# A change to a kernel

A Trainium2 kernel in raw Bass. Each change is traced through the code before it is run; then its result is given, and at the end why.

## The inputs

From the reference program:

~~~python
kernel_name = 'mk_flamingo_gated_d4_seqx_r8_7a48c4'
~~~

The reference program's inputs, by name, type and shape:

~~~text
x: float32 [8, 128, 128]
ctx_1024: float32 [8, 77, 128]
mask_Bx1xS2_ik0: int32 [8, 1, 77]
mask_Bx1xSxS2_ik1: int32 [8, 1, 128, 77]
g_xattn: float32 [4]
g_ffn: float32 [4]
L0_xattn_Wu: float32 [128, 32]
L0_xattn_Wv: float32 [128, 32]
L0_ffn_gate_w: float32 [8, 128]
L0_ffn_wg: float32 [8, 128, 176]
L0_ffn_wu: float32 [8, 128, 176]
L0_ffn_wd: float32 [8, 176, 128]
L0_ffn_swg: float32 [128, 352]
L0_ffn_swu: float32 [128, 352]
L0_ffn_swd: float32 [352, 128]
L1_xattn_Wq: float32 [128, 128]
L1_xattn_bq: float32 [128]
L1_ffn_ln_g: float32 [128]
L1_ffn_ln_b: float32 [128]
L1_ffn_router_w: float32 [128, 8]
L1_ffn_up_W: float32 [8, 128, 512]
L1_ffn_up_b: float32 [8, 512]
L1_ffn_down_W: float32 [8, 512, 128]
L1_ffn_down_b: float32 [8, 128]
L1_ffn_spec0_W: float32 [2, 512, 512]
L1_ffn_spec0_b: float32 [2, 512]
L1_ffn_ln0_g: float32 [2, 512]
L1_ffn_ln0_b: float32 [2, 512]
L1_ffn_spec1a_W: float32 [2, 512, 256]
L1_ffn_spec1a_b: float32 [2, 256]
L1_ffn_spec1b_W: float32 [2, 256, 512]
L1_ffn_spec1b_b: float32 [2, 512]
L1_ffn_ln1_g: float32 [2, 512]
L1_ffn_ln1_b: float32 [2, 512]
L1_ffn_spec2_W: float32 [2, 512, 512]
L1_ffn_spec2_b: float32 [2, 512]
L2_xattn_W: float32 [128, 256]
L2_xattn_b: float32 [128]
L2_ffn_w_gate: float32 [352, 128]
L2_ffn_w_up: float32 [352, 128]
L2_ffn_w_down: float32 [128, 352]
L3_xattn_Wq: float32 [8, 8]
L3_xattn_Wk: float32 [8, 8]
L3_xattn_Wv: float32 [8, 8]
L3_xattn_Wo: float32 [128, 128]
L3_xattn_bo: float32 [128]
L3_ffn_router_w: float32 [128, 8]
L3_ffn_router_b: float32 [8]
L3_ffn_w1: float32 [8, 128, 512]
L3_ffn_b1: float32 [8, 512]
L3_ffn_w2: float32 [8, 512, 128]
L3_ffn_b2: float32 [8, 128]
~~~

## The kernel

This version passes the check below. Parts that the changes do not touch are left out, as marked.

~~~python
import numpy as np
import concourse.bass as bass
from concourse import mybir
from contextlib import ExitStack
B, S, D = 8, 128, 128
T = B * S
KC = 77
NH, DK = 16, 8
R0 = 32
E = 8
HALF = 512
TH = HALF // S
I0 = 176
F1, F2 = 512, 256
F3 = 512
I2 = 352
QB = 16
EPS = 1e-5
MASKED = -1.0e30
RAWCOLS, WCOLS = 3072, 6144
E0P = 5
U0COLS = 4 * I0 + 3 * D
RING = (0, 1, 2, 3, 6, 7)
HELD = ("o_copy", "o_sum", "o_turn", "o_up", "o_scale", "z_copy", "z_low", "z_turn", "x_last", "x_gate", "y_copy", "y_back", "y_sum", "y_stats", "y_scale", "x_turn", "x_copy", "q_up", "q_copy",
        "late_scale", "late_stats", "late_norm")
JOBS = ("up", "spec0", "spec1a", "spec1b", "spec2", "turn", "wgt", "spread")
def weave(*lists):
    out = []
    for n in range(max(len(x) + i for i, x in enumerate(lists))):
        for i, x in enumerate(lists):
            if 0 <= n - i < len(x):
                out.append(x[n - i])
    return out
# ... lines 34 to 36 left out
    def area(unit, kind, base, cols, rows=128):
        raw = at["raw"] if at["raw"] + cols <= RAWCOLS else 0
        at["raw"] = raw + cols
        areas.append(dict(unit=unit, kind=kind, base=base, cols=cols, rows=rows, raw=raw, n=len(areas)))
# ... lines 41 to 59 left out
    def piece(kind, layer, e, h, i, **more):
        unit = {0: 0, 1: E0P, 3: E0P + E}[layer] + e
        return dict(kind=kind, layer=layer, e=e, h=h, i=i, unit=unit, **more)
    def strips(unit, kinds=None):
        out = []
        for a in areas:
            if a["unit"] == unit and (kinds is None or a["kind"] in kinds):
                n = -(-a["cols"] // HALF)
                for k in range(n):
                    c0, c1 = a["cols"] * k // n, a["cols"] * (k + 1) // n
                    out.append(dict(kind="split", layer=None, unit=unit, area=a, c0=c0, c1=c1, last=k == n - 1))
        return out
    def group(kind, layer, e, h, n, **more):
        return [piece(kind, layer, e, h, i, **more) for i in range(n)]
# ... lines 74 to 77 left out
    def dealt(items, more, per):
        out = []
        for s in items:
            out.append(s)
            out += more[:per]
            more = more[per:]
        return out, more
    order = {0: [], 1: [], 3: []}
    before = {0: strips(0), 1: strips(E0P), 3: strips(E0P + E) + strips(E0P + E + 1) + strips(E0P + E + 2) + strips(E0P + E + 3)}
# ... lines 87 to 113 left out
    def down_of(layer, e, h, buf):
        g = group("down", layer, e, h, 4, buf=buf)
        turned = [piece("wgt", layer, e, k, 0) for k in range(2)]
        spread = lambda h: [piece("spread", layer, e, h, 0)]
        if e == 0 and h == 0:
            return g
        if e == 0:
            return g + turned + spread(0) + spread(1)
        return g[:3] + spread(h) + g[3:]
# ... lines 123 to 188 left out
    def up3(n):
        a = group("up", 3, *x[n], 4, buf=n % 4)
        for m in a:
            m["hi"] = "act" if m["i"] % 2 == 0 or n in (0, 3, 4) else "dve"
        return a
    def down3(n):
        g = group("down", 3, *x[n], 4, buf=n % 4)
        return g[:3] + [piece("spread", 3, *x[n], 0)] + g[3:] if n >= 2 else g
# ... lines 197 to 270 left out
def program(nc, a, out):
    fp32, fp32r = mybir.dt.float32, mybir.dt.float32r
    bf16, i32, u32 = mybir.dt.bfloat16, mybir.dt.int32, mybir.dt.uint32
    ALU, ACT, AX = mybir.AluOpType, mybir.ActivationFunctionType, mybir.AxisListType
    BEFORE, ORDER, READERS, AREAS = plan()
    NRING = len(RING)
    LAST0, LAST1, LAST3 = ORDER[0][-1], ORDER[1][-1], ORDER[3][-1]
    def group(ring, g):
        return ring[:, (g % 4) * GH * KC:(g % 4 + 1) * GH * KC]
# ... lines 280 to 297 left out
    def area_loads(r):
        if r["unit"] >= E0P and r["kind"] == "inner" and (r["unit"] - E0P) % 4 == 1:
            g = (r["unit"] - E0P) // 4
            return [(0, 4 * F2, a["L1_ffn_spec1a_W"][g].rearrange("(c p) f -> p c f", p=128)),
                    (4 * F2, 2 * F1, a["L1_ffn_spec1b_W"][g].rearrange("(c p) f -> p c f", p=128))]
        return [(0, r["cols"], area_source(r))]
    def area_of(unit, kind):
        return next(r for r in AREAS if r["unit"] == unit and r["kind"] == kind)
    def hidden_ready(unit, h, kinds, i):
        return max(s["hid"] for layer in ORDER for s in ORDER[layer]
                   if s["kind"] in kinds and s["unit"] == unit and s["h"] == h and s["i"] == i)
    ctx = ExitStack()
    with ctx:
        def sb(name, shape, dt=fp32):
            return ctx.enter_context(nc.sbuf_tensor(name, shape, dt))
        def sem(name):
            return ctx.enter_context(nc.semaphore(name))
        X = sb("X", [128, B, D])
        XN = sb("XN", [128, B, D])
        XT = sb("XT", [128, T])
# ... lines 318 to 320 left out
        CTX = sb("CTX", [KC, B, D])
        CT = sb("CT", [128, B * KC])
        V1 = sb("V1", [KC, B, NH * (DK + 1)])
        RAW = sb("RAW", [128, RAWCOLS])
        WH = sb("WH", [128, WCOLS], fp32r)
        WL = sb("WL", [128, WCOLS], fp32r)
# ... lines 327 to 332 left out
        def over(name, i, shape):
            return nc.alloc_sbuf_tensor_at(name, shape, fp32, offset=hidden_at + i * hidden_bytes)
        G = sb("G", [128, 4, HALF])
        turned_at = nc.sbuf_base
        SN = sb("SN", [128, 2, 4 * HALF])
        XM = nc.alloc_sbuf_tensor_at("XM", [128, B, D], fp32, offset=turned_at + 4 * 2 * NH * KC)
        WGS = nc.alloc_sbuf_tensor_at("WGS", [128, B, 3 * 32], bf16, offset=ctx_at + 4 * 10 * B * E)
        WGT = sb("WGT", [3 * 32, T], bf16)
        PICK = sb("PICK", [3 * 32, E], bf16)
        BDK = nc.alloc_sbuf_tensor_at("BDK", [128, B, GH * KC], fp32, offset=turned_at)
        HID = [(H1h[:, 0, :], H1l[:, 0, :]), (H1h[:, 1, :], H1l[:, 1, :]),
               (H2h[:, 0, :], H2l[:, 0, :]), (H2h[:, 1, :], H2l[:, 1, :])]
        ATT = over("ATT", 0, [128, 8 * HALF])
        ATT3 = over("ATT3", 1, [128, 8 * HALF])
        ATT2 = over("ATT2", 2, [128, 8 * HALF])
        QT = [ATT[:, 3 * HALF:4 * HALF], ATT[:, 7 * HALF:8 * HALF]]
        SUB = ATT[:, 0:NH * KC]
        PB = ATT[:, 4 * HALF:4 * HALF + NH * KC]
        PT = ATT2[0:KC, 0:NH * S]
        ON = ATT2[:, 2048:3072]
        ONT = over("ATT4", 3, [128, 8 * HALF])[:, 2048:3072]
        K3T = ATT3[:, 2048:2048 + B * KC]
        OT = ATT3[:, 3072:4096]
        U0T = ATT2[0:R0, 2048:2048 + T]
        VP0 = ATT3[0:R0, 0:B * KC]
        CR = G[0:B, 0, 0:D]
        QA = ATT[:, 0:T]
        QC = ATT[:, 1024:2048]
        QD = ATT[:, 2048:3072]
        XQ = ATT2[:, 0:T]
        HG = ATT2[:, 1024:1024 + 2 * I2]
        HQ = ATT[:, 3072:3072 + 2 * I2]
        HQT = ATT3[:, 0:2 * 3 * S]
        ident = sb("ident", [128, 128])
        identb = sb("identb", [128, 128], bf16)
        ones = sb("ones", [1, 128])
        onesr = sb("onesr", [33, 128], fp32r)
        HM = sb("HM", [128, NH])
        HG4 = sb("HG4", [128, GH])
        REV = sb("REV", [128, B, E])
        TG = sb("TG", [128, 8])
        GB = sb("GB", [128, 8])
# ... lines 375 to 379 left out
        LNG = sb("LNG", [128, 2])
# ... lines 381 to 385 left out
        ROW = over("ROW", 3, [33, 4 * F1])
# ... lines 387 to 389 left out
        B2A = sb("B2A", [1, D])
# ... lines 391 to 393 left out
        WQK = sb("WQK", [128, 3 * DK])
        BD3 = G[:, 1, 0:3 * D].rearrange("p (m d) -> p m d", m=3)
        WO3 = sb("WO3", [128, D])
        BO3 = sb("BO3", [1, D])
# ... lines 398 to 401 left out
        MI = nc.alloc_sbuf_tensor_at("MI", [128, B * KC], i32, offset=hidden_at + hidden_bytes + 4 * 2752)
        MB1 = sb("MB1", [128, B * KC], bf16)
        MB3 = nc.alloc_sbuf_tensor_at("MB3", [128, B * KC], bf16, offset=ctx_at + 4 * 10 * B * E)
        ANY = sb("ANY", [128, B])
        CS = sb("CS", [128, B])
        ST = sb("ST", [128, B, 6])
        MV = sb("MV", [128, B, 2])
        VE = sb("VE", [128, B])
        RSTD = sb("RSTD", [128, B])
        NM = sb("NM", [128, B])
        NMR = sb("NMR", [128, B])
        MHALF = sb("MHALF", [128, B])
        MX = sb("MX", [128, NH])
        RC = sb("RC", [128, NH])
        RT = nc.alloc_sbuf_tensor_at("RT", [128, 10, B * E], fp32, offset=ctx_at)
        WB = XN[:, :, :].rearrange("p b d -> p (b d)")
        YW = nc.alloc_sbuf_tensor_at("YW", [128, T], fp32, offset=ctx_at)
        RM = sb("RM", [128, 4, B])
        WG = sb("WG", [128, B * E])
        QS = sb("QS", [128, 2, 64])
        PS = [ctx.enter_context(nc.psum_tensor(f"PS{i}", [128, HALF], fp32)) for i in range(8)]
# ... lines 423 to 430 left out
        var_ready, rstd_ready, xn_ready = sem("var_ready"), sem("rstd_ready"), sem("xn_ready")
# ... lines 432 to 436 left out
        a0_pt, a0_ptc, a0_o = sem("a0_pt"), sem("a0_ptc"), sem("a0_o")
        q_full, q_ready = sem("q_full"), sem("q_ready")
        v1_ready, k3_full, k3_ready, v3_full, v3_ready = (sem("v1_ready"), sem("k3_full"), sem("k3_ready"),
                                                          sem("v3_full"), sem("v3_ready"))
        bd3_ready = sem("bd3_ready")
        bdk_ready, s_full, sub_done, exp_done = sem("bdk_ready"), sem("s_full"), sem("sub_done"), sem("exp_done")
        pt_full, pt_act, pt_dve, o_full, o_done = sem("pt_full"), sem("pt_act"), sem("pt_dve"), sem("o_full"), sem("o_done")
        heads_ready = sem("heads_ready")
        ot_ready, back_full = sem("ot_ready"), sem("back_full")
        ont_full, ont_ready, wo_full = sem("ont_full"), sem("ont_ready"), sem("wo_full")
        max_done = sem("max_done")
        cs_ready, cr_full, cr_ready, a2_full = sem("cs_ready"), sem("cr_full"), sem("cr_ready"), sem("a2_full")
        logit_full, dif_ready, gate_exp = sem("logit_full"), sem("dif_ready"), sem("gate_exp")
        wg_ready, wgs_ready = sem("wg_ready"), sem("wgs_ready")
        hi_done, lo_done = sem("hi_done"), sem("lo_done")
        y0_full, y0_copied, y_turned = sem("y0_full"), sem("y0_copied"), sem("y_turned")
        y_added, x_done = sem("y_added"), sem("x_done")
        act_high = sem("act_high")
        ring_full, act_freed, dve_freed = sem("ring_full"), sem("act_freed"), sem("dve_freed")
# ... lines 456 to 463 left out
        SCORE_BANK, SCORE_AFTER = {0: [], B: []}, {0: [], B: []}
        for first in (0, B):
# ... lines 466 to 472 left out
        def down_bank(layer, d):
            return PS[4 + (d + (layer == 3)) % 2]
        def copied_out(g):
            return (pt_dve, g // NG + 1) if g % NG == NG - 1 else (pt_act, (NG - 1) * (g // NG) + g % NG + 1)
        def unit_used(eng, unit):
            if unit < E0P:
                eng.wait_ge(y0_full, 2)
            else:
                eng.wait_ge(down_full, max(s["down"] for layer in (1, 3) for s in ORDER[layer]
                                           if s["kind"] == "down" and s["unit"] == unit))
        def reader(j):
            name, n = READERS[j]
            return {"act": act_freed, "dve": dve_freed, "split": split_done}[name], n
        def ring_bank(layer, j):
            return PS[RING[(j - ORDER[layer][0]["job"]) % NRING]]
        def weights(r, c0, c1, rows=None):
            rows = r["rows"] if rows is None else rows
            return WH[0:rows, r["base"] + c0:r["base"] + c1], WL[0:rows, r["base"] + c0:r["base"] + c1]
        FIRST = [
# ... lines 492 to 496 left out
        SMALL = [
# ... lines 498 to 508 left out
        ROWS = []
# ... lines 510 to 518 left out
        SMALL_IN = 16 * len(SMALL)
# ... lines 520 to 553 left out
        def _(pool):
            steps = [0]
            def step(ins):
                steps[0] += 1
                ins.then_inc(pool_step, 1)
                pool.wait_ge(pool_step, steps[0])
            g = nc.gpsimd
            step(g.memset(ident[:, :], 0.0))
            g.affine_select(out=ident[:, :], in_=ident[:, :], compare_op=ALU.not_equal, fill=1.0, base=0,
                            pattern=[[-1, 128]], channel_multiplier=1).then_inc(pool_const, 1)
            g.memset(ones[:, :], 1.0).then_inc(pool_const, 1)
            g.memset(onesr[:, :].bitcast(fp32), 1.0).then_inc(pool_const, 1)
            step(g.memset(HM[:, :], 1.0))
# ... lines 567 to 573 left out
            last.then_inc(pool_const, 1)
            pool.wait_ge(pool_const, 6)
            def rstd(*steps):
                for k in steps:
                    h = NORM_HALF[k]
                    c = slice(TH * h, TH * h + TH)
                    pool.wait_ge(var_ready, k + 1)
                    if k >= 2:
                        pool.wait_ge(xn_ready, TH * (k - 1))
                    step(g.tensor_tensor(RSTD[:, c], VE[:, c], MHALF[:, c], ALU.pow))
                    g.tensor_tensor(NMR[:, c], NM[:, c], RSTD[:, c], ALU.mult).then_inc(rstd_ready, 1)
            def low_part(s):
                r = s["area"]
                pool.wait_ge(hi_done, s["strip"])
                hi, lo = weights(r, s["c0"], s["c1"])
                g.tensor_tensor(lo, RAW[0:r["rows"], r["raw"] + s["c0"]:r["raw"] + s["c1"]], hi.bitcast(fp32),
                                ALU.subtract).then_inc(lo_done, 1)
            def mixture(layer):
                for s in ORDER[layer]:
                    if s["kind"] == "split":
                        low_part(s)
                    elif s["kind"] in ("spec0", "spec1b"):
                        i = TH * s["h"] + s["i"]
                        pool.wait_ge(tvar_ready, s["norm"])
                        g.tensor_tensor(RSTD[:, i:i + 1], VE[:, i:i + 1], MHALF[:, 0:1], ALU.pow).then_inc(trstd_ready, 1)
                    elif s["kind"] == "weigh" and 0 < s["e"] < E - 1:
                        d = s["d"]
                        pool.wait_ge(down_free, d)
                        y = XT[:, s["h"] * HALF:(s["h"] + 1) * HALF]
                        if s["add"] > 1:
                            pool.wait_ge(y_added, s["add"] - 1)
                        g.tensor_tensor(y, y, YW[:, (d % 2) * HALF:(d % 2 + 1) * HALF], ALU.add).then_inc(y_added, 1)
            def prepare(layer):
                for s in BEFORE[layer]:
                    low_part(s)
            def head_keys(layer, kt, some):
                if layer == 1 and 0 in some:
                    pool.wait_ge(heads_ready, 1)
                for b in some:
                    keys = kt[:, b * KC:(b + 1) * KC].rearrange("p (o k) -> p o k", o=1)
                    heads = HG4[:, :].rearrange("p (h o) -> p h o", o=1)
                    g.tensor_tensor(BDK[:, b, :].rearrange("p (h k) -> p h k", h=GH),
                                    keys.to_broadcast([128, GH, KC]), heads.to_broadcast([128, GH, KC]),
                                    ALU.mult).then_inc(bdk_ready, 1)
            rstd(0, 1)
            step(g.memset(PICK[:, :], 0.0))
# ... lines 620 to 623 left out
            g.memset(ROWr[:, :].bitcast(fp32), 0.0).then_inc(rowr_zero, 1)
            pool.wait_ge(in_ctx, 16)
            step(g.memset(V1[:, :, :], 1.0))
            g.tensor_copy(V1[:, :, :].rearrange("k b (h d) -> k b h d", h=NH)[:, :, :, 0:DK],
                          CTX[:, :, :].rearrange("k b (h d) -> k b h d", h=NH)).then_inc(v1_ready, 1)
            rstd(2, 3)
            mixture(0)
            pool.wait_ge(ct_ready, 2)
            rstd(4)
            pool.wait_ge(split_done, LAST0["hid"])
            head_keys(1, CT, range(2))
            rstd(5)
            head_keys(1, CT, range(2, B))
            for k in range(4):
                pool.wait_ge(row_high, k + 1)
                pool.wait_ge(bdk_ready, B)
                if k:
                    pool.wait_ge(row_ready, k)
                c = slice(k * F1, (k + 1) * F1)
                g.tensor_tensor(ROWr[32:33, c], ROW[32:33, c], ROWr[32:33, c].bitcast(fp32),
                                ALU.subtract).then_inc(row_ready, 1)
            pool.wait_ge(row_ready, 4)
            prepare(1)
            rstd(6)
            rstd(7, 8, 9)
            mixture(1)
            pool.wait_ge(k3_ready, 2)
            head_keys(3, K3T, range(2))
            rstd(10, 11)
            head_keys(3, K3T, range(2, 5))
            rstd(12, 13, 14, 15)
            head_keys(3, K3T, range(5, B))
            for b in range(2, B):
                for s in BEFORE[3][3 * b - 6:3 * b - 3]:
                    low_part(s)
            for s in BEFORE[3][3 * B - 6:]:
                low_part(s)
            rstd(16, 17)
            mixture(3)
        @block.scalar
        def _(act):
            s = nc.scalar
            for dst, src in FIRST:
                act.dma_start(dst, src).then_inc(in_first, 16)
            def copy(o, i):
                return s.activation(o, i, ACT.Copy)
            def high_part(s_):
                r = s_["area"]
                if s_["strip"] == r["first"]:
                    act.wait_ge(loaded[r["n"]], 16 * len(area_loads(r)))
                    if r["after_unit"] is not None:
                        unit_used(act, r["after_unit"])
                hi, _ = weights(r, s_["c0"], s_["c1"])
                copy(hi, RAW[0:r["rows"], r["raw"] + s_["c0"]:r["raw"] + s_["c1"]]).then_inc(hi_done, 1)
            def scaled(n, h, src, dst):
                act.wait_ge(rstd_ready, NORM_STEP[n, h] + 1)
                for t in range(TH * h, TH * h + TH):
                    s.activation(dst[:, t, :], src[:, t, :], ACT.Identity, scale=RSTD[:, t:t + 1],
                                 bias=NMR[:, t:t + 1]).then_inc(xn_ready, 1)
            def turned(k, split=False, affine=False, halves=range(2), bank=None):
                for h in halves:
                    full = PS[6 + h] if bank is None else bank
                    act.wait_ge(xnt_full, 2 * k + h + 1)
                    c = slice(h * HALF, (h + 1) * HALF)
                    for d, ready in ((XT[:, c], xt_ready), (XTh[:, c], xth_ready))[0:1 + split]:
                        if affine:
                            last = s.activation(d, full[:, :], ACT.Identity, scale=LNG[:, 0:1], bias=LNG[:, 1:2])
                        else:
                            last = copy(d, full[:, :])
                        last.then_inc(ready, 1)
            def y0_out(h):
                act.wait_ge(y0_full, h + 1)
                copy(XT[:, h * HALF:(h + 1) * HALF], PS[4 + h][:, :]).then_inc(y0_copied, 1)
            def queries(h, bank):
                act.wait_ge(in_small, SMALL_IN)
                act.wait_ge(q_full, h + 1)
                s.activation(QT[h], bank[:, :], ACT.Identity, bias=BQ1[:, 0:1]).then_inc(q_ready, 1)
# ... lines 701 to 816 left out
            def bias_row(k):
                act.wait_ge(in_rows, 16 * len(ROWS))
                act.wait_ge(rowr_zero, 1)
                c = slice(k * F1, (k + 1) * F1)
                copy(ROWr[0:1, c], ROW[0:1, c])
                copy(ROWr[32:33, c], ROW[32:33, c]).then_inc(row_high, 1)
            def heads_turned(h, bank=PS[5]):
                act.wait_ge(ont_full, h + 1)
                copy(ONT[:, h * HALF:(h + 1) * HALF], bank[:, :]).then_inc(ont_ready, 1)
# ... lines 826 to 849 left out
            def gate(n):
                act.wait_ge(dif_ready, n + 1)
                s.activation(RT[:, 1, :], RT[:, 0, :], ACT.Exp).then_inc(gate_exp, 1)
# ... lines 853 to 882 left out
            def silu(p):
                for t in (2 * p, 2 * p + 1):
                    m = t % 2
                    act.wait_ge(f2_up, t + 1)
                    if p >= 1:
                        act.wait_ge(f2_used, t - 1)
                    s.activation(HG[:, m * I2:(m + 1) * I2], PS[2 * m][:, 0:I2], ACT.Silu).then_inc(f2_silu, 1)
# ... lines 890 to 908 left out
        def _(dve):
            v = nc.vector
            steps = [0]
            def step(ins):
                steps[0] += 1
                ins.then_inc(dve_step, 1)
            def settle():
                dve.wait_ge(dve_step, steps[0])
            def now(ins):
                step(ins)
                settle()
            def tg(i):
                return TG[:, i:i + 1]
            def moments(h, src):
                for t in range(TH * h, TH * h + TH):
                    step(v.bn_stats(ST[:, t, :], src[:, t, :]))
            def variances(n, h):
                settle()
                for t in range(TH * h, TH * h + TH):
                    step(v.bn_aggr(MV[:, t, :], ST[:, t, :]))
                settle()
                c = slice(TH * h, TH * h + TH)
                step(v.tensor_scalar(NM[:, c], MV[:, c, 0], -1.0, None, ALU.mult))
                v.tensor_scalar(VE[:, c], MV[:, c, 1], EPS, None, ALU.add).then_inc(var_ready, 1)
                settle()
            def stats(n, h, src):
                moments(h, src)
                variances(n, h)
            def norm(n, src, arrive=None):
                for h in range(2):
                    if arrive:
                        arrive(h)
                    stats(n, h, src)
            def low_of_xt(n, halves=range(2)):
                for h in halves:
                    dve.wait_ge(xth_ready, 2 * n + h + 1)
                    c = slice(h * HALF, (h + 1) * HALF)
                    v.tensor_tensor(XTl[:, c], XT[:, c], XTh[:, c].bitcast(fp32), ALU.subtract).then_inc(xtl_ready, 1)
            def per_token(m, row):
                return m[:, row, :].rearrange("p (t o) -> p t o", o=1).to_broadcast([128, B, E])
# ... lines 949 to 1013 left out
            def mixture(n, layer):
# ... lines 1015 to 1034 left out
                def tile_stats(s):
                    i = TH * s["h"] + s["i"]
                    bank = ring_bank(layer, s["job"])
                    dve.wait_ge(ring_full, s["job"] + 1)
                    now(v.bn_stats(ST[:, i, :], bank[:, :]))
                    now(v.bn_aggr(MV[:, i, :], ST[:, i, :]))
                    v.tensor_scalar(VE[:, i:i + 1], MV[:, i, 1:2], EPS, None, ALU.add).then_inc(tvar_ready, 1)
                def tile_scale(s):
                    i = TH * s["h"] + s["i"]
                    bank = ring_bank(layer, s["job"])
                    dve.wait_ge(trstd_ready, s["norm"])
                    v.tensor_scalar(SN[:, s["h"], s["i"] * F1:(s["i"] + 1) * F1], bank[:, :], MV[:, i, 0:1],
                                    RSTD[:, i:i + 1], ALU.subtract, ALU.mult).then_inc(dve_freed, 1)
                for s in ORDER[layer]:
                    kind, i, j = s["kind"], s.get("i"), s["job"]
# ... lines 1050 to 1106 left out
                    elif kind == "late_stats":
                        dve.wait_ge(xn_ready, TH * (NORM_STEP[3, 1] + 1))
                        stats(4, 1, XN)
                    elif kind == "late_norm":
# ... lines 1111 to 1113 left out
            def stream(h):
                return X[:, TH * h:TH * h + TH, :].rearrange("p b d -> p (b d)")
            def y0_summed(h, bank):
                dve.wait_ge(y_turned, h + 1)
                now(v.tensor_tensor(stream(h), bank[:, :], stream(h), ALU.add))
            def second_half_normed(i):
                if i == 2:
                    y0_summed(1, PS[5])
                elif i == 3:
                    moments(1, X)
                elif i == 4:
                    variances(2, 1)
            def summed(n):
                def arrive(h):
                    dve.wait_ge(y_turned, 2 * n + h + 1)
                    now(v.tensor_tensor(stream(h), PS[6 + h][:, :], stream(h), ALU.add))
                return arrive
            def gated(full, bank, gain):
                def arrive(h):
                    dve.wait_ge(full, h + 1)
                    now(v.scalar_tensor_tensor(stream(h), PS[bank + h][:, :], gain, stream(h), ALU.mult, ALU.add))
                return arrive
            def projection_added(h):
                dve.wait_ge(wo_full, h + 1)
                now(v.scalar_tensor_tensor(stream(h), PS[5][:, :], tg(3), stream(h), ALU.mult, ALU.add))
            def projected_half(i):
                if i == 28:
                    projection_added(0)
                elif i == 29:
                    moments(0, X)
                elif i == 30:
                    variances(8, 0)
                elif i == B * NG + 2:
                    low_of_xt(2, (0,))
            def stream_plus_norm(h):
                xn = XN[:, TH * h:TH * h + TH, :].rearrange("p b d -> p (b d)")
                return v.scalar_tensor_tensor(stream(h), xn, tg(5), stream(h), ALU.mult, ALU.add)
            def first_half_normed(i):
                if i == 1:
                    moments(0, X)
                elif i == 2:
                    variances(3, 0)
                elif i == 6:
                    dve.wait_ge(xn_ready, TH * (NORM_STEP[3, 0] + 1))
                    moments(0, XN)
                elif i == 7:
                    variances(4, 0)
                elif i == 10:
                    step(stream_plus_norm(0))
            def attention(first, layer):
                g0 = first * NG
                def bank(g):
                    return PS[SCORE_BANK[first][g - g0]][:, 0:GH * KC].rearrange("p (h k) -> p h k", h=GH)
                def peak(g):
                    dve.wait_ge(s_full, g + 1)
                    v.tensor_reduce(MX[:, (g % 4) * GH:(g % 4 + 1) * GH], bank(g), AX.X, ALU.max).then_inc(max_done, 1)
                def below(g):
                    dve.wait_ge(max_done, g + 1)
                    if g - g0 >= 4:
                        dve.wait_ge(exp_done, g - 3)
                    top = MX[:, (g % 4) * GH:(g % 4 + 1) * GH].rearrange("p (h o) -> p h o", o=1)
                    v.tensor_tensor(group(SUB, g).rearrange("p (h k) -> p h k", h=GH), bank(g),
                                    top.to_broadcast([128, GH, KC]), ALU.subtract).then_inc(sub_done, 1)
                def evacuate(g):
                    dve.wait_ge(pt_full, g + 1)
                    v.tensor_copy(PT[:, (g % 4) * HALF:(g % 4 + 1) * HALF], PS[3 + g % 2][0:KC, :]).then_inc(pt_dve, 1)
                def weighted(b):
# ... lines 1181 to 1192 left out
                    else:
                        v.tensor_tensor(ON[:, t * D:(t + 1) * D].rearrange("p (h d) -> p h d", h=NH), o[:, :, 0:DK],
                                        rc, ALU.mult).then_inc(o_done, 1)
                for i in range(B * NG + WEIGH_LAG):
                    if i < B * NG:
# ... lines 1198 to 1237 left out
            def quantise(src, n, parts=128, scratch=None):
                for k in range(8):
                    quantise_step(k, src, n, parts, scratch)
            def scaled_back(dst, n, parts=128, scratch=None):
                nb = n // QB
                p = slice(0, parts)
                blk = lambda x: x.rearrange("p (b k) -> p b k", k=QB)
                m = (scratch or (QA, QC))[0][p, 0:n]
                scale = QS[p, 0, 0:nb].rearrange("p (b o) -> p b o", o=1).to_broadcast([parts, nb, QB])
                return v.tensor_tensor(blk(dst), blk(m), scale, ALU.mult)
            def quantise_weights(i, step):
                if i == 0 and step == 0:
                    now(v.tensor_reduce(CS[:, :], CT[:, :].rearrange("p (b k) -> p b k", b=B), AX.X, ALU.add))
                    v.tensor_scalar(CS[:, :], CS[:, :], 1.0 / KC, None, ALU.mult).then_inc(cs_ready, 1)
                    dve.wait_ge(in_w2, 16 * len(LAYER2))
                if i == 0 and step == 0:
# ... lines 1254 to 1282 left out
            now(v.tensor_scalar(ANY[:, :], ANY[:, :], tg(1), None, ALU.mult))
            v.tensor_scalar(MB1[:, :], MI[:, :], 0.0, MASKED, ALU.is_equal, ALU.mult).then_inc(const_copied, 1)
            dve.wait_ge(const_copied, 2)
            for i in range(2):
# ... lines 1287 to 1296 left out
            def weighted_values(h):
                dve.wait_ge(a0_o, h + 1)
                for t in range(TH):
                    b = TH * h + t
                    step(v.scalar_tensor_tensor(X[:, b, :], PS[h][:, t * D:(t + 1) * D], RC[:, b:b + 1], X[:, b, :],
                                                ALU.mult, ALU.add))
                settle()
            norm(1, X, weighted_values)
            low_of_xt(0, (0,))
            mixture(0, 0)
            attention(0, 1)
            stats(3, 1, X)
            mixture(1, 1)
            summed(1)(0)
            stats(5, 0, X)
            summed(1)(1)
            stats(5, 1, X)
            dve.wait_ge(mask3_in, 16)
            now(v.tensor_scalar(MB3[:, :], MI[:, :], 0.0, MASKED, ALU.is_equal, ALU.mult))
            norm(6, X, gated(a2_full, 0, tg(2)))
            for h in range(2):
                dve.wait_ge(xn_ready, 6 * B + TH * (h + 1))
                quantise(XN[:, TH * h:TH * h + TH, :].rearrange("p b d -> p (b d)"), HALF)
                scaled_back(XQ[:, h * HALF:(h + 1) * HALF], HALF).then_inc(xq_ready, 1)
                dve.wait_ge(xq_ready, h + 1)
            def down_added(p):
                dve.wait_ge(f2_down, 2 * p + 2)
                for t in (2 * p, 2 * p + 1):
                    v.scalar_tensor_tensor(X[:, t, :], PS[6 + t % 2][:, 0:D], tg(6), X[:, t, :],
                                           ALU.mult, ALU.add).then_inc(f2_added, 1)
                dve.wait_ge(f2_added, 2 * p + 2)
            for p in range(B // 2):
                for t in (2 * p, 2 * p + 1):
                    dve.wait_ge(f2_silu, t + 1)
                    m = t % 2
                    v.tensor_tensor(QD[:, m * I2:(m + 1) * I2], HG[:, m * I2:(m + 1) * I2], PS[2 * m + 1][:, 0:I2],
                                    ALU.mult).then_inc(f2_used, 1)
                dve.wait_ge(f2_used, 2 * p + 2)
                quantise(QD[:, 0:2 * I2], 2 * I2)
# ... lines 1336 to 1349 left out
        def _(pe):
            t_ = nc.tensor
            def mm(o, l, r, start=True, stop=True):
                return t_.matmul(o, l, r, start=start, stop=stop)
            def mm3(o, l, r, start, stop):
                mm(o, l[0], r[0], start, False)
                mm(o, l[0], r[1], False, False)
                return mm(o, l[1], r[0], False, stop)
            def keep_clock(n, bank=PS[5]):
                for _ in range(n):
                    mm(bank[:, :], identb[:, :], MB1[:, 0:HALF])
            def turn(k, src, ready, halves=range(2), bank=None):
                for h in halves:
                    full = PS[6 + h] if bank is None else bank
                    for t in range(TH):
                        i = TH * h + t
                        ready(i)
                        last = t_.transpose(full[:, t * S:(t + 1) * S], src(i), ident[:, :])
                    last.then_inc(xnt_full, 1)
            def y0_back(h, bank):
                pe.wait_ge(y0_copied, h + 1)
                for t in range(TH):
                    at = h * HALF + t * S
                    last = t_.transpose(bank[:, t * D:(t + 1) * D], XT[:, at:at + S], ident[:, :])
                last.then_inc(y_turned, 1)
            def queries(h, bank):
                pe.wait_ge(in_small, SMALL_IN)
                pe.wait_ge(xt_ready, 4 + h + 1)
                mm(bank[:, :], WQ1[:, :], XT[:, h * HALF:(h + 1) * HALF]).then_inc(q_full, 1)
            def normed(n, buf):
                return lambda i: buf[:, i, :], lambda i: pe.wait_ge(xn_ready, TH * NORM_STEP[n, i // TH] + i % TH + 1)
            def logits(n, w, k, bank=PS[4]):
                for t in range(B):
                    if t % TH == 0:
                        pe.wait_ge(xt_ready, 2 * k + t // TH + 1)
                    last = mm(bank[:, t * E:(t + 1) * E], XT[:, t * S:(t + 1) * S], w)
                last.then_inc(logit_full, 1)
            def mixture(n, layer, first_xtl, part=slice(None)):
                start = ORDER[layer][0]["job"]
                def ring(j):
                    if j >= start + NRING:
                        pe.wait_ge(*reader(j - NRING))
                    elif RING[j - start] < 6:
                        if layer == 3:
                            pe.wait_ge(sub_done, 2 * B * NG)
                    else:
                        if layer == 0:
                            pe.wait_ge(xth_ready, first_xtl + 1)
                        else:
                            pe.wait_ge(o_done, (B if layer == 1 else 2 * B) + RING[j - start] - 7)
                    return ring_bank(layer, j)
                for s in ORDER[layer][part]:
# ... lines 1402 to 1432 left out
                    def cols(pair, c0, n, p=128):
                        return tuple(m[0:p, c0:c0 + n] for m in pair)
                    def use(kind):
                        r = area_of(u, kind)
                        if i == 0:
                            pe.wait_ge(lo_done, r["ready"])
                        return r
# ... lines 1440 to 1467 left out
                    elif kind == "up":
                        w = weights(use("up"), i * 128, (i + 1) * 128)
                        pe.wait_ge(xtl_ready, first_xtl + h + 1)
                        mm3(ring(j)[:, :], w, x, True, True).then_inc(ring_full, 1)
                    elif kind in ("spec1a", "spec2"):
                        width = F2 if kind == "spec1a" else F1
# ... lines 1474 to 1540 left out
            def turn_back(n, halves=range(2)):
                for b in [TH * h + t for h in halves for t in range(TH)]:
                    if b % TH == 0:
                        pe.wait_ge(y_added, (LAST1 if n == 1 else LAST3)["add"] - 1 + b // TH)
                    last = t_.transpose(PS[6 + b // TH][:, (b % TH) * D:(b % TH + 1) * D], XT[:, b * S:(b + 1) * S], ident[:, :])
                    if b % TH == TH - 1:
                        last.then_inc(y_turned, 1)
            def attention(first, mb):
                g0 = first * NG
                def score_bank(g):
                    return PS[SCORE_BANK[first][g - g0]][:, 0:GH * KC]
                def products(g):
                    b, t = g // NG, g // NG - first
                    if g % NG == 0:
                        pe.wait_ge(bdk_ready, b + 1)
                    if SCORE_AFTER[first][g - g0] is not None:
                        pe.wait_ge(sub_done, g0 + SCORE_AFTER[first][g - g0] + 1)
                    if not first and g - g0 == PAIRS[0]:
                        pe.wait_ge(q_ready, 2)
                    if not first and g % NG == 0 and t % TH == 0:
                        pe.wait_ge(q_ready, t // TH + 1)
                    r = slice((g % NG) * GH * DK, (g % NG + 1) * GH * DK)
                    mm(score_bank(g), QT[t // TH][r, (t % TH) * S:(t % TH + 1) * S], BDK[r, t, :], True, False)
                def masked(g):
                    t = g // NG - first
                    mask = mb[:, t * KC:(t + 1) * KC].rearrange("p (o k) -> p o k", o=1).to_broadcast([128, GH, KC])
                    mm(score_bank(g).rearrange("p (h k) -> p h k", h=GH), identb[:, :], mask, False, True).then_inc(s_full, 1)
                def scores(i):
                    some = (i,) if not paired(first, i) else (i, i + 1) if i % 2 == 0 else ()
                    for k in some:
                        products(g0 + k)
                    for k in some:
                        masked(g0 + k)
                def due(i, lag):
                    issued = lambda j: j - lag if not paired(first, j) or j % 2 == 0 else j - 1 - lag
                    return [k for k in range(issued(i - 1) + 1, issued(i) + 1) if 0 <= k < B * NG]
                def transposes(g):
                    pe.wait_ge(exp_done, g + 1)
                    if g - g0 >= 2:
                        pe.wait_ge(*copied_out(g - 2))
                    for m in range(GH):
                        last = t_.transpose(PS[3 + g % 2][0:KC, m * S:(m + 1) * S],
                                            group(PB, g)[:, m * KC:(m + 1) * KC], ident[:, :])
                    last.then_inc(pt_full, 1)
# ... lines 1585 to 1597 left out
                def values_back(b):
                    pe.wait_ge(ot_ready, b + 1)
                    for k in range(NG):
                        at = (b % 2) * HALF + k * S
                        last = t_.transpose(PS[6 + b % 2][:, k * GH * DV:(k + 1) * GH * DV], OT[:, at:at + S], ident[:, :])
                    last.then_inc(back_full, 1)
                for i in range(B * NG + BACK_LAG):
                    if not first:
                        second_half(i)
                    if i < B * NG:
                        scores(i)
                    if i < TURN_LAG:
                        keep_clock(3, PS[7])
                    if not first and i == B * NG + 1:
                        pe.wait_ge(sub_done, g0 + B * NG - 3)
                        keep_clock(6, PS[SCORE_BANK[first][B * NG - 4]])
                    for k in due(i, TURN_LAG):
                        transposes(g0 + k)
                    for k in due(i, VALUE_LAG):
                        values(g0 + k)
                    b = first + (i - BACK_LAG) // NG
                    if b >= first and (i - BACK_LAG) % NG == NG - 1:
                        values_back(b)
                    if first:
                        first_half(i)
            def first_half(i):
                if i == 25:
                    pe.wait_ge(sub_done, B * NG + PAIRS[B])
                    heads_turned(0)
                elif i == 27:
                    projected(0)
                elif i == B * NG:
                    turn(7, *normed(8, XN), halves=(0,), bank=PS[5])
                elif i in (B * NG + 2, B * NG + 3):
                    pe.wait_ge(sub_done, 2 * B * NG)
                    keep_clock(2, PS[1])
                elif i in DRAIN:
                    mixture(2, 3, 4, DRAIN[i])
            def second_half(i):
                if i == 1:
                    y0_back(1, PS[5])
                elif i == 9:
                    turn(2, *normed(2, XN), halves=(1,), bank=PS[5])
                elif i == 12:
                    queries(1, PS[5])
                elif i == B * NG + 3:
                    turn(3, *normed(4, XM), halves=(0,), bank=PS[5])
            def heads_turned(h, bank=PS[5]):
                pe.wait_ge(o_done, B + TH * (h + 1))
                for t in range(TH):
                    b = TH * h + t
                    last = t_.transpose(bank[:, t * S:(t + 1) * S], ON[:, b * D:(b + 1) * D], ident[:, :])
                last.then_inc(ont_full, 1)
            def projected(h):
                out3 = lambda t: PS[5][:, t * D:(t + 1) * D]
                pe.wait_ge(ont_ready, h + 1)
                for t in range(TH):
                    mm(out3(t), ones[:, :], BO3[:, :], t == 0, False)
                for t in range(TH):
                    b = TH * h + t
                    last = mm(out3(t), ONT[:, b * S:(b + 1) * S], WO3[:, :], False, t == TH - 1)
                last.then_inc(wo_full, 1)
            pe.wait_ge(pool_const, 6)
            pe.wait_ge(in_ctx, 16)
            for b in range(B):
                last = t_.transpose(PS[4 + b // 4][:, (b % 4) * KC:(b % 4 + 1) * KC], CTX[:, b, :], ident[0:KC, 0:KC])
                if b % 4 == 3:
                    last.then_inc(ctxt_full, 1)
            for i in range(2):
                turn(0, *normed(0, XN), halves=(i,))
                pe.wait_ge(ct_ready, i + 1)
                if i == 0:
                    pe.wait_ge(in_first, 16 * len(FIRST))
                mm(PS[2 + i][0:R0, 0:4 * KC], Wv[:, :], CT[:, i * 4 * KC:(i + 1) * 4 * KC]).then_inc(a0_up, 1)
            for i in range(2):
                pe.wait_ge(xt_ready, i + 1)
                mm(PS[i][0:R0, :], Wu[:, :], XT[:, i * HALF:(i + 1) * HALF]).then_inc(a0_up, 1)
            pe.wait_ge(const_copied, 2)
            pe.wait_ge(a0_upc, 2)
# ... lines 1677 to 1698 left out
            pe.wait_ge(v1_ready, 1)
            attention(0, MB1)
            mixture(1, 1, 2)
            pe.wait_ge(act_freed, LAST1["act"])
            pe.wait_ge(split_done, LAST1["hid"])
            turn_back(1, (0,))
            pe.wait_ge(cs_ready, 1)
            pe.wait_ge(in_w2, 16 * len(LAYER2))
            mm(PS[1][0:B, 0:D], CS[:, :], W2A[:, D:2 * D], True, False)
            mm(PS[1][0:B, 0:D], ones[:, 0:B], B2A[:, :], False, True).then_inc(cr_full, 1)
            out2 = lambda t: PS[t // TH][:, (t % TH) * D:(t % TH + 1) * D]
            def context_part(h):
                for t in range(TH * h, TH * h + TH):
                    mm(out2(t), ident[0:B, t:t + 1].to_broadcast([B, S]), CR, t % TH == 0, False)
            def stream_part(h):
                pe.wait_ge(xt_ready, 8 + h + 1)
                for t in range(TH * h, TH * h + TH):
                    last = mm(out2(t), XT[:, t * S:(t + 1) * S], W2A[:, 0:D], False, t % TH == TH - 1)
                last.then_inc(a2_full, 1)
            pe.wait_ge(bd3_ready, 1)
            for i in range(2):
                mm(PS[2 + i][:, 0:4 * KC], BD3[:, 1, :], CT[:, i * 4 * KC:(i + 1) * 4 * KC]).then_inc(k3_full, 1)
            turn_back(1, (1,))
            pe.wait_ge(cr_ready, 1)
            context_part(0)
            keep_clock(7)
            turn(4, *normed(5, XN), halves=(0,))
            context_part(1)
            keep_clock(2)
            stream_part(0)
            keep_clock(6)
            turn(4, *normed(5, XN), halves=(1,))
            for b in range(TH):
                last = mm(PS[4][0:KC, b * D:(b + 1) * D], CT[:, b * KC:(b + 1) * KC], BD3[:, 2, :])
            last.then_inc(v3_full, 1)
            stream_part(1)
            for b in range(TH, B):
# ... lines 1736 to 1749 left out
            quantised = lambda i: XQ[:, i * D:(i + 1) * D], lambda i: pe.wait_ge(xq_ready, i // TH + 1)
            pe.wait_ge(xn_ready, 6 * B + TH)
            keep_clock(14)
            turn(5, *quantised, halves=(0,))
            pe.wait_ge(wq_copied, 1)
            def up2(p):
                if p % 2 == 0:
                    pe.wait_ge(xt_ready, 10 + p // 2 + 1)
                for t in (2 * p, 2 * p + 1):
                    m = 2 * (t % 2)
                    if p >= 1:
                        pe.wait_ge(f2_used, t - 1)
                    mm(PS[m][:, 0:I2], XT[:, t * S:(t + 1) * S], W2Q[:, 0:I2])
                    mm(PS[m + 1][:, 0:I2], XT[:, t * S:(t + 1) * S], W2Q[:, I2:2 * I2]).then_inc(f2_up, 1)
            up2(0)
            turn(5, *quantised, halves=(1,))
# ... lines 1766 to 1788 left out
            for i in range(2):
                pe.wait_ge(xt_ready, 12 + i + 1)
                mm(PS[i][:, :], BD3[:, 0, :], XT[:, i * HALF:(i + 1) * HALF]).then_inc(q_full, 1)
            pe.wait_ge(v3_ready, 2)
            pe.wait_ge(q_ready, 4)
# ... lines 1794 to 1796 left out
            turn_back(2)
GH = 4
NG = NH // GH
NORM_STEP = {(n, h): 2 * n + h for n in range(9) for h in range(2)}
NORM_STEP.update({(3, 0): 6, (4, 0): 7, (3, 1): 8, (4, 1): 9})
NORM_HALF = {k: h for (n, h), k in NORM_STEP.items()}
PAIRS = {0: 14, B: 22}
DRAIN = {B * NG + 4: slice(0, 1), B * NG + 5: slice(1, 2)}
DRAIN_END = 2
def paired(first, i):
    return i < PAIRS[B] if first else PAIRS[0] <= i < B * NG
TURN_LAG, EVAC_LAG, VALUE_LAG, BACK_LAG, WEIGH_LAG = 3, 3, 5, 7, 9
DV = 32
def layouts(x):
    c = np.ascontiguousarray
    cols = lambda m: c(np.moveaxis(m.reshape(m.shape[0], -1, 128), 2, 0).reshape(128, -1))
    own = ["x", "ctx_1024", "mask_Bx1xS2_ik0", "mask_Bx1xSxS2_ik1", "g_xattn", "g_ffn", "L0_xattn_Wu", "L0_xattn_Wv",
           "L0_ffn_wg", "L0_ffn_wu", "L0_ffn_wd", "L0_ffn_swg", "L0_ffn_swu", "L0_ffn_swd",
           "L1_ffn_router_w", "L1_ffn_up_W", "L1_ffn_down_W", "L1_ffn_spec0_W", "L1_ffn_spec1a_W",
# ... lines 1816 to 1830 left out
    r["L3_WqkvT_heads"] = c(np.tile(np.concatenate([x[f"L3_xattn_W{k}"].T for k in "qkv"], axis=1), (NH, 1)))
# ... lines 1832 to 1837 left out
def kernel(**inputs):
    import concourse.bacc as bacc
    from concourse.bass_utils import run_bass_kernel_spmd
    nc = bacc.Bacc("TRN2", target_bir_lowering=False, num_devices=1)
    arrays, handles = {}, {}
    for name, m in layouts({k: np.asarray(v) for k, v in inputs.items()}).items():
        arrays[f"in_{name}"] = m
        handles[name] = nc.dram_tensor(f"in_{name}", m.shape, mybir.dt.from_np(m.dtype), kind="ExternalInput").ap()
    out = nc.dram_tensor("out", (B, S, D), mybir.dt.float32, kind="ExternalOutput").ap()
    program(nc, handles, out)
    r = run_bass_kernel_spmd(nc, [arrays], core_ids=[0])
    return r.results[0]["out"]
~~~

## The check

Each version is built for the chip and then run in the instruction-level simulator with its race detector on. The run must end, and the outputs must be finite and agree with the reference within bounds. A version can fail by a data race, a semaphore race, a deadlock, NaN or inf, wrong values, a read of memory that it has not written, or a refusal by the build. The simulator fills memory that was never written with NaN and refuses most reads of bytes that still belong to an earlier tile.

## Change 1, to the kernel above

~~~diff
--- before.py
+++ after.py
@@ -356,6 +356,7 @@
         U0T = ATT2[0:R0, 2048:2048 + T]
         VP0 = ATT3[0:R0, 0:B * KC]
         CR = G[0:B, 0, 0:D]
+        BOW = G[:, 2, 0:D]
         QA = ATT[:, 0:T]
         QC = ATT[:, 1024:2048]
         QD = ATT[:, 2048:3072]
@@ -443,6 +444,7 @@
         pt_full, pt_act, pt_dve, o_full, o_done = sem("pt_full"), sem("pt_act"), sem("pt_dve"), sem("o_full"), sem("o_done")
         heads_ready = sem("heads_ready")
         ot_ready, back_full = sem("ot_ready"), sem("back_full")
+        bias_ready, bias_added = sem("bias_ready"), sem("bias_added")
         ont_full, ont_ready, wo_full = sem("ont_full"), sem("ont_ready"), sem("wo_full")
         max_done = sem("max_done")
         cs_ready, cr_full, cr_ready, a2_full = sem("cs_ready"), sem("cr_full"), sem("cr_ready"), sem("a2_full")
@@ -653,6 +655,12 @@
             head_keys(3, K3T, range(2, 5))
             rstd(12, 13, 14, 15)
             head_keys(3, K3T, range(5, B))
+            pool.wait_ge(bias_ready, 1)
+            for h in range(2):
+                x = X[:, TH * h:TH * h + TH, :]
+                pool.wait_ge(xn_ready, TH * (NORM_STEP[7, h] + 1))
+                g.tensor_tensor(x, x, BOW.rearrange("p (o d) -> p o d", o=1).to_broadcast([128, TH, D]),
+                                ALU.add).then_inc(bias_added, 1)
             for b in range(2, B):
                 for s in BEFORE[3][3 * b - 6:3 * b - 3]:
                     low_part(s)
@@ -1134,14 +1142,15 @@
                     now(v.scalar_tensor_tensor(stream(h), PS[bank + h][:, :], gain, stream(h), ALU.mult, ALU.add))
                 return arrive
             def projection_added(h):
+                dve.wait_ge(bias_added, h + 1)
                 dve.wait_ge(wo_full, h + 1)
                 now(v.scalar_tensor_tensor(stream(h), PS[5][:, :], tg(3), stream(h), ALU.mult, ALU.add))
             def projected_half(i):
-                if i == 28:
+                if i == 29:
                     projection_added(0)
-                elif i == 29:
+                elif i == 30:
                     moments(0, X)
-                elif i == 30:
+                elif i == 31:
                     variances(8, 0)
                 elif i == B * NG + 2:
                     low_of_xt(2, (0,))
@@ -1309,6 +1318,8 @@
             mixture(1, 1)
             summed(1)(0)
             stats(5, 0, X)
+            dve.wait_ge(cr_full, 1)
+            v.tensor_scalar(BOW, PS[1][:, D:2 * D], tg(3), None, ALU.mult).then_inc(bias_ready, 1)
             summed(1)(1)
             stats(5, 1, X)
             dve.wait_ge(mask3_in, 16)
@@ -1625,8 +1636,10 @@
                     pe.wait_ge(sub_done, B * NG + PAIRS[B])
                     heads_turned(0)
                 elif i == 27:
+                    keep_clock(2)
+                elif i == 28:
                     projected(0)
-                elif i == B * NG:
+                elif i == B * NG + 1:
                     turn(7, *normed(8, XN), halves=(0,), bank=PS[5])
                 elif i in (B * NG + 2, B * NG + 3):
                     pe.wait_ge(sub_done, 2 * B * NG)
@@ -1652,10 +1665,8 @@
                 out3 = lambda t: PS[5][:, t * D:(t + 1) * D]
                 pe.wait_ge(ont_ready, h + 1)
                 for t in range(TH):
-                    mm(out3(t), ones[:, :], BO3[:, :], t == 0, False)
-                for t in range(TH):
                     b = TH * h + t
-                    last = mm(out3(t), ONT[:, b * S:(b + 1) * S], WO3[:, :], False, t == TH - 1)
+                    last = mm(out3(t), ONT[:, b * S:(b + 1) * S], WO3[:, :])
                 last.then_inc(wo_full, 1)
             pe.wait_ge(pool_const, 6)
             pe.wait_ge(in_ctx, 16)
@@ -1705,7 +1716,8 @@
             pe.wait_ge(cs_ready, 1)
             pe.wait_ge(in_w2, 16 * len(LAYER2))
             mm(PS[1][0:B, 0:D], CS[:, :], W2A[:, D:2 * D], True, False)
-            mm(PS[1][0:B, 0:D], ones[:, 0:B], B2A[:, :], False, True).then_inc(cr_full, 1)
+            mm(PS[1][0:B, 0:D], ones[:, 0:B], B2A[:, :], False, True)
+            mm(PS[1][:, D:2 * D], ones[:, :], BO3[:, :]).then_inc(cr_full, 1)
             out2 = lambda t: PS[t // TH][:, (t % TH) * D:(t % TH + 1) * D]
             def context_part(h):
                 for t in range(TH * h, TH * h + TH):
@@ -1723,6 +1735,7 @@
             context_part(0)
             keep_clock(7)
             turn(4, *normed(5, XN), halves=(0,))
+            pe.wait_ge(bias_ready, 1)
             context_part(1)
             keep_clock(2)
             stream_part(0)
~~~

### Trace

**Step 1. Inventory.**
- `BOW` names `G[:, 2, 0:D]`, 128 columns.
- Two semaphores are added, `bias_ready` and `bias_added`.
- Pool adds `BOW` to both halves of `X`, waiting `bias_ready` 1 and `xn_ready`.
- `projection_added` also waits `bias_added`; the DVE positions 28/29/30 become 29/30/31.
- DVE writes `BOW` from `PS[1][:, D:2 * D]` times `tg(3)`.
- PE in `first_half`: `keep_clock(2)` at 27, `projected(0)` at 28, `turn(7...)` at `B * NG + 1`.
- `projected` loses its bias matmuls.
- A third matmul goes to `PS[1]` before `cr_full`.
- PE waits `bias_ready` before `context_part(1)`.

**Step 2. BOW against the other views of G.** `CR` is slot 0 and `BD3` is slot 1, so neither overlaps slot 2. Can layer 3 reuse slot 2 before Pool has read it? Its `up` pieces wait `lo_done` for their unit. Pool issues those `low_part` calls from `BEFORE[3]` after both bias additions, and each half of the bias also gates `projection_added(h)`. The earlier use of slot 2 precedes the new write: PE waits `act_freed` and `split_done` for `LAST1` before issuing the matmuls behind `cr_full`, and DVE has left its own `mixture(1, 1)`. The unseen part of `mixture` could hold another reader, but no printed line shows one.

**Step 3. Pool on X.** For h=0 the wait is TH * (14 + 1) = 60, for h=1 it is 64. Norm 7 increments `xn_ready` four times a half after 56, so 60 and 64 are the ends of its halves. The DVE moments precede `var_ready`, then `rstd_ready`, then the ACT reads that give `xn_ready`; the Pool write therefore follows those readers. Pool has already issued `rstd(12, 13, 14, 15)`, so it does not hold back the signal it waits for. GpSimd touches SBUF only here, which is legal, and the broadcast shape is [128, 4, 128] on both sides. DVE then reads `X` after `bias_added` h+1. This closes.

**Step 4. Arithmetic.** Old: X + tg(3) * (bias + heads·WO3). New: (X + tg(3)·bias) + tg(3) * heads·WO3. The values are the same but for rounding. The norm 7 input is read before the bias is added, so it is unchanged. The four matmuls of `projected` now each use `start=True` on disjoint columns of bank 5. The Trainium skill's PSUM page states that `first_mm` clears bits and not data, so finished columns survive.

**Step 5. The third matmul in PS[1].** The pair on `PS[1][0:B, 0:D]` is closed before the new start, so clearing bits loses nothing. The product has K=1, `ones` [1,128] by `BO3` [1,128], giving the bias on 128 partitions. Which list loads `BO3`, and which wait covers that load, is in lines left out; the earlier read is not judged. `context_part(1)` overwrites bank 1 only after `bias_ready`, which closes PE against DVE. Is there a cycle? DVE signals after `stats(5, 0, X)` and `cr_full`; PE reaches its wait after `turn(4...)` half 0, which needs only the norm from `stats(5, 0, X)`. There is no cycle.

**Step 6. Another reader of bank 1.** The copy into `CR` that raises `cr_ready` is not in the printed DVE lines after `mixture(1, 1)`, and Pool cannot read PSUM, so it is probably on ACT in a left-out part. It would wait `cr_full`, as the new DVE read does, and nothing printed orders the two. The PSUM page counts reads by two engines in one bank and quadrant as a collision. `stats(5, 0, X)` may separate them in time, but does not order them. This stays a secondary risk.

**Step 7. PE at i = 25 to 28.** With NG = 4, B * NG = 32. At the end of i=25, `heads_turned(0)` transposes four tiles of `ON` into `PS[5]` and raises `ont_full` to 1. ACT then runs `copy(ONT[:, h * HALF:(h + 1) * HALF], bank[:, :])` from `PS[5]` and raises `ont_ready`. Before the change, the next PE write to bank 5 was at 27, in `projected(0)`, behind `pe.wait_ge(ont_ready, h + 1)`. Now 27 runs `keep_clock(2)`, whose default is `bank=PS[5]`: two matmuls of `identb` by `MB1` over all 512 columns, with no wait of its own. The `ont_ready` wait comes only at 28.

**Step 8. Does another wait between 25 and 27 close that?**
- i=26: `scores` waits `sub_done`, a DVE signal. `transposes` of local group 23 waits `exp_done` for 23 and `copied_out` of 21. `values_back(12)` waits `ot_ready` 13, since (26 - 7) % 4 = 3.
- i=27: `transposes` of 24 waits `exp_done` for 24 and `copied_out` of 22. `values` of 22 needs the evacuation of 22, whose transposes PE issued at i=25 before `heads_turned(0)`.

All of these concern work whose inputs PE supplied before the head transposes. ACT can satisfy them without having made the `ONT` copy. They would order it only if ACT placed the copy ahead of one of those signals. The ACT order in `attention` is left out, as is `values`, so that placement is not visible. EVAC_LAG = 3 puts the evacuation of 22 at ACT step 25, and a copy of data finished at the end of PE step 25 naturally falls after it.

**Step 9. Consequence.** On the printed lines the write at 27 and the ACT read of bank 5 are unordered. They share the bank and all quadrants; if the overwrite lands early, `ONT` holds mask products. The `sub_done` guards beside the later `keep_clock(2, PS[1])` protect another bank and have no counterpart here.

**Step 10. Later shifts.** DVE adds the projection at 29, after PE 28, and takes variances at 31; PE turns at 33, and `low_of_xt` stays at 34. `keep_clock(2, PS[1])` at 34 and 35 keeps its wait. The ACT positions are unseen, and no cycle shows in the printed order.

**Step 11. Weighing.** The strongest candidate is the unguarded `keep_clock(2)` into `PS[5]` at i=27 against the `ONT` copy. The two readers of bank 1 come second, met earlier but resting on an unseen engine choice and on read against read. Both are the same class. The forecast is a data race; the doubt is the unseen ACT order.

Verdict before the run: it fails with a data race (chance of passing: 30 in 100).

### Result

The version failed with a data race.

~~~text
PsumBankConflict: PSUM bank conflict (core 0): DVE READ(PS1) and the earlier Activation READ(PS1) both use PSUM bank 1, partitions 0-31, and nothing orders them: the earlier instruction is Activation instruction #535 and engine DVE is only synchronized with Activation instructions through #534.
Prior Instruction I-1672 : ACT Activation wait:S[cr_full]>=1 out=[dt.float32@G_set:[[2048, 8], [1, 128]]] in=[dt.float32@PS1_set:[[512, 8], [1, 128]], 0, 1, 0] func=ActivationFunctionType.Copy  update:S[cr_ready]++1
Current Instruction I-3683 : DVE TensorScalarPtr wait:S[cr_full]>=1 out=[dt.float32@G_set+1024:[[2048, 128], [1, 128]]] in=[dt.float32@PS1_set+128:[[512, 128], [1, 128]], dt.float32@TG_set+3:[[8, 128], [1, 1]]] op0=AluOpType.mult reverse0=False op1=AluOpType.bypass reverse1=False apply_transpose=False is_tensor_scalar_addr=False is_scalar_tensor_tensor=False is_tensor_tensor_scan=False negate_second_output=False  update:S[bias_ready]++1
~~~

## Trying a fix

Step 6 found it: ACT #535 copies CR from PS1, the DVE BOW read follows only cr_full, and DVE knows ACT through #534. The DVE read must follow cr_ready. Step 7's keep_clock(2) into PS[5] has the same missing order against the ONT copy and needs ont_ready.

~~~diff
--- before.py
+++ after.py
@@ -1319,5 +1319,5 @@
             summed(1)(0)
             stats(5, 0, X)
-            dve.wait_ge(cr_full, 1)
+            dve.wait_ge(cr_ready, 1)
             v.tensor_scalar(BOW, PS[1][:, D:2 * D], tg(3), None, ALU.mult).then_inc(bias_ready, 1)
             summed(1)(1)
@@ -1637,4 +1637,5 @@
                     heads_turned(0)
                 elif i == 27:
+                    pe.wait_ge(ont_ready, 1)
                     keep_clock(2)
                 elif i == 28:
~~~

The ACT copy raises cr_ready after its read and itself waits cr_full, so both orders close. DVE was already synchronized through #534, so no ACT work before the copy needs later DVE work. The ont_ready wait stands where projected(0) had it, at 27. The remaining risk is the shifted DVE and PE positions against left-out ACT steps, and the unseen load of BO3; neither looks likely to fail. Chance of passing: 84 in 100.

The patched version passed the check.

The run confirms that `dve.wait_ge(cr_ready, 1)` cures the reported fault; the patched version was not run on a chip. It gives up the overlap of the `CR` copy and the `BOW` read in bank 1. The `ont_ready` wait gives back the order that `projected(0)` had at i=27. No run tested that hunk alone, and "the same missing order" rests on ACT's left-out order in `attention`, so it is not proven.

## Why change 1 failed

The deciding rule is in the message and in the Trainium skill's PSUM page: access is guarded by bank and quadrant, reads against reads included, so disjoint columns do not help. A shared producer's semaphore releases both readers and orders neither after the other. The earlier kernel had no DVE read of `PS[1]` at this place, so the ACT copy had no partner there.

On a chip the PSUM page reports `PSUM_COLLISION` and wrong read data when a ScalarE and a VectorE read overlap.

The trace in hindsight. Step 6 found the real pair. Its placement of the `CR` copy on ACT was a guess from left-out lines, which the message confirms. Step 11 then misranked it: "The strongest candidate is the unguarded `keep_clock(2)`" is false, since the reported fault is the bank 1 pair that it put second. The forecast of a data race held.

Steps 7 to 9, on `PS[5]`, rest on the unseen ACT order in `attention`. The message does not settle them, and neither does the patched version, which puts an `ont_ready` wait before that `keep_clock(2)` and passed with both hunks together. No printed run shows whether the unguarded write raced.

To carry over. When a change adds a second engine's read of a PSUM bank in a quadrant that another engine also reads, check that some chain of waits orders one read after the completion of the other, in either direction. A wait by both on the producer's semaphore is not such a chain, and disjoint columns do not remove the need for one.
